# A change to a kernel

A Trainium2 kernel in raw Bass. Each change is traced through the code before it is run; then its result is given, and at the end why.

## The inputs

The reference program's inputs, by name, type and shape:

~~~text
x: float32 [4, 256, 128]
ctx_768: float32 [4, 256, 96]
mask_BxS2_bk0: bool [4, 256]
g_xattn: float32 [1]
g_ffn: float32 [1]
L0_xattn_ln_x_g: float32 [96]
L0_xattn_ln_x_b: float32 [96]
L0_xattn_ln_l_g: float32 [128]
L0_xattn_ln_l_b: float32 [128]
L0_xattn_qn_g: float32 [64]
L0_xattn_kn_g: float32 [64]
L0_xattn_Wq: float32 [128, 128]
L0_xattn_Wkv: float32 [256, 96]
L0_xattn_Wlkv: float32 [256, 128]
L0_xattn_Wo: float32 [128, 128]
L0_xattn_bo: float32 [128]
L0_ffn_expert_sel: float32 [32, 128]
L0_ffn_keys: float32 [32, 128, 64]
L0_ffn_values: float32 [32, 64, 128]
~~~

## The kernel

This version passes the check below. Parts that the changes do not touch are left out, as marked.

~~~python
from contextlib import ExitStack
import numpy as np
import concourse.bass as bass
from concourse import mybir
P = 128
ALU = mybir.AluOpType
ACT = mybir.ActivationFunctionType
F32 = mybir.dt.float32
F32R = mybir.dt.float32r
BF16 = mybir.dt.bfloat16
U8 = mybir.dt.uint8
B, S, D, DC = 4, 256, 128, 96
HEADS, DH = 2, 64
E, F = 32, 64
TOP = 4
SH = 97
EC = E * F // P
NT = B * S // P
BT = S // P
KT = 2 * BT
HALF = 2
HB = B // HALF
HT = NT // HALF
HN = HT * P
G = 6
GR = G - HEADS
NR = KT * HEADS + BT * HEADS
LN_EPS = 1e-5
RMS_EPS = 1e-8
BIG = 2.0 ** 100
# ... lines 31 to 36 stand in the diff
V_LG, V_LB, V_CG, V_CB, V_QG, V_KG, V_GX, V_GF = range(8)
A_COLS = A_VEC + 8
B_WO, B_SEL = 0, HEADS * WOA
# ... lines 40 to 79 stand in the diff
        def sb(name, shape, dt=F32):
            return ctx.enter_context(nc.sbuf_tensor(name, shape, dt))
        def sem(name):
            return ctx.enter_context(nc.semaphore(name))
        x = sb("x", [P, NT, D])
        cx = sb("cx", [P, NT, DC])
        wa = sb("wa", [P, A_COLS])
        wb = sb("wb", [P, B_COLS])
        mask_u8 = sb("mask_u8", [P, B, S], U8)
        keys = sb("keys", [P, EC * P])
        values = sb("values", [P, EC * P])
        ident = sb("ident", [P, P])
        ident_b = sb("ident_b", [P, P], BF16)
        expand = sb("expand", [3 * E, EC * P], BF16)
        shift_l = sb("shift_l", [SH, B, KT * P], BF16)
        shift_r = sb("shift_r", [SH, B, S], BF16)
        mask_b = sb("mask_b", [P, B, KT * P], BF16)
        k_hi, k_lo = sb("k_hi", [P, EC * P], F32R), sb("k_lo", [P, EC * P], F32R)
        v_hi, v_lo = sb("v_hi", [P, EC * P], F32R), sb("v_lo", [P, EC * P], F32R)
        sel_hi, sel_lo = sb("sel_hi", [P, E], F32R), sb("sel_lo", [P, E], F32R)
        tanh_g = sb("tanh_g", [P, 2])
        bn_in = sb("bn_in", [P, HALF, 2 * HT, 6])
        mv_in = sb("mv_in", [P, HALF, 2 * HT, 2])
        var_in = sb("var_in", [P, HALF, 2 * HT])
# ... lines 104 to 110 stand in the diff
        sq = sb("sq", [P, B, NR, DH])
        ss = sb("ss", [P, B, NR])
        ms = sb("ms", [P, B, NR])
        ln_qk = sb("ln_qk", [P, HALF, HB * NR])
        rs_qk = sb("rs_qk", [P, HALF, 4, HB * NR])
        qk = sq
        kT_hi, kT_lo = sb("kT_hi", [P, B, KT * P], F32R), sb("kT_lo", [P, B, KT * P], F32R)
        qT_hi, qT_lo = sb("qT_hi", [P, B, S], F32R), sb("qT_lo", [P, B, S], F32R)
        gq = sb("gq", [P, 1])
        junk = sb("junk", [P, 2, KT * P], BF16)
        mx = sb("mx", [P, B, BT, HEADS])
        shift_c = sb("shift_c", [P, B, BT, SH], BF16)
        prob = sb("prob", [P, 2, KT, S])
        oT = sb("oT", [DH + 1, 2, HEADS, S])
        rsum = sb("rsum", [P, NT, HEADS])
        rsum_g = sb("rsum_g", [P, NT, HEADS])
        x_mid0 = sb("x_mid0", [P, NT, D])
        x_mid = sb("x_mid", [P, NT, D])
# ... lines 129 to 133 left out
        xm = xn
        xm_hi, xm_lo = sb("xm_hi", [P, HALF, HN], F32R), sb("xm_lo", [P, HALF, HN], F32R)
        logit = sb("logit", [P, NT, E + 8])
# ... lines 137 to 152 stand in the diff
        H_BANK, G_BANK, ACC_BANK = (0, 1), 2, (3, 7)
        in_x = [sem(f"in_x{h}") for h in range(HALF)]
        in_cx = [sem(f"in_cx{h}") for h in range(HALF)]
        in_wa, in_wb, in_mask = sem("in_wa"), sem("in_wb"), sem("in_mask")
        in_keys, in_values = sem("in_keys"), sem("in_values")
        out_done = sem("out_done")
# ... lines 159 to 167 stand in the diff
        ms_ready, qk_ready = sem("ms_ready"), sem("qk_ready")
        qk_lo_ready = sem("qk_lo_ready")
        max_taken, mx_ready, shift_set = sem("max_taken"), sem("mx_ready"), sem("shift_set")
        mid_ready, var_mid_ready, xm_ready, xm_lo_ready = sem("mid_ready"), sem("var_mid_ready"), sem("xm_ready"), sem("xm_lo_ready")
# ... lines 172 to 177 stand in the diff
        prob_ready, oT_ready = sem("prob_ready"), sem("oT_ready")
        xm_hi_ready, exp_ready, gateT_ready = sem("xm_hi_ready"), sem("exp_ready"), sem("gateT_ready")
        relu_ready, yT_ready = sem("relu_ready"), sem("yT_ready")
        inT_done, proj_done, qkT_done = sem("inT_done"), sem("proj_done"), sem("qkT_done")
        max_done, mxT_done, score_done = sem("max_done"), sem("mxT_done"), sem("score_done")
        attend_done, out_done_pe, xmT_done = sem("attend_done"), sem("out_done_pe"), sem("xmT_done")
        logit_done, gateT_done = sem("logit_done"), sem("gateT_done")
        up_done, spread_done, down_done, resT_done = sem("up_done"), sem("spread_done"), sem("down_done"), sem("resT_done")
        def vec(v):
            return wa[:, A_VEC + v:A_VEC + v + 1]
        block = ctx.enter_context(nc.Block())
        @block.sync
        def _(sp):
            for h in range(HALF):
                t = slice(HT * h, HT * h + HT)
                sp.dma_start(x[:, t, :], x_in[:, t, :]).then_inc(in_x[h], 16)
                sp.dma_start(cx[:, t, :], ctx_in[:, t, :]).then_inc(in_cx[h], 16)
                if h == 0:
                    sp.dma_start(wa[:, :], wa_in).then_inc(in_wa, 16)
                    sp.dma_start(mask_u8[:, :, :].rearrange("p b s -> p (b s)"),
                                 mask_in.to_broadcast([P, B * S])).then_inc(in_mask, 16)
            sp.dma_start(wb[:, :], wb_in).then_inc(in_wb, 16)
            sp.dma_start(keys[:, :], keys_in).then_inc(in_keys, 16)
            sp.dma_start(values[:, :], values_in).then_inc(in_values, 16)
            for h in range(HALF):
                t = slice(HT * h, HT * h + HT)
# ... lines 204 to 207 left out
        def _(pool):
            pool.memset(ident[:, :], 0.0).then_inc(ident_zero, 1)
            pool.wait_ge(ident_zero, 1)
            pool.affine_select(out=ident[:, :], in_=ident[:, :], compare_op=ALU.not_equal, fill=1.0, base=0,
# ... lines 212 to 218 stand in the diff
            pool.memset(shift_c[:, :, :, 32:SH:64], 1.0).then_inc(shift_ready, 1)
            pool.memset(ident_b[:, :], 0.0).then_inc(ident_zero, 1)
            pool.wait_ge(ident_zero, 2)
            pool.affine_select(out=ident_b[:, :], in_=ident_b[:, :], compare_op=ALU.not_equal, fill=1.0, base=0,
# ... lines 223 to 261 stand in the diff
            def then(ins):
                steps[0] += 1
                ins.then_inc(dve_step, 1)
                dve.wait_ge(dve_step, steps[0])
            def newton(y, v, w):
# ... lines 267 to 273 stand in the diff
                dve.wait_ge(in_cx[h], 16)
                for j in range(HT):
                    last = dve.bn_stats(bn_in[:, h, HT + j, :], cx[:, HT * h + j, :])
                then(last)
                for j in range(2 * HT):
                    last = dve.bn_aggr(mv_in[:, h, j, :], bn_in[:, h, j, :])
                then(last)
# ... lines 281 to 286 stand in the diff
                for j in range(HT):
                    last = dve.tensor_scalar(xn[:, HT * h + j, :], x[:, HT * h + j, :], mv_in[:, h, j, 0:1],
                                             rs_in[:, h, 3, j:j + 1], ALU.subtract, ALU.mult)
                    last = dve.tensor_scalar(cn[:, HT * h + j, :], cx[:, HT * h + j, :], mv_in[:, h, HT + j, 0:1],
                                             rs_in[:, h, 3, HT + j:HT + j + 1], ALU.subtract, ALU.mult)
                    last.then_inc(xn_ready, 1)
                if h == 0:
# ... lines 294 to 310 stand in the diff
                dve.tensor_scalar(ms[:, bb, :], ss[:, bb, :], 1.0 / DH, RMS_EPS * RMS_EPS, ALU.mult, ALU.max).then_inc(ms_ready, 1)
                dve.wait_ge(ms_ready, h + 1)
                dve.wait_ge(y0_qk, h + 1)
                newton(rs_qk[:, h, 0, :], ms[:, bb, :].rearrange("p b r -> p (b r)"), rs_qk[:, h, :, :])
                for b in range(HB * h, HB * h + HB):
                    r0 = NR * (b - HB * h)
                    for lo, hi, src, n in ((0, KT * HEADS, proj[:, b, :, 2:4, 0:DH], KT),
                                           (KT * HEADS, NR, proj[:, b, BT:, 0:2, 0:DH], BT)):
                        r = rs_qk[:, h, 3, r0 + lo:r0 + hi].rearrange("p (t a) -> p t a", t=n).unsqueeze(3)
                        dve.tensor_tensor(qk[:, b, lo:hi, :].rearrange("p (t a) d -> p t a d", t=n), src,
                                          r.to_broadcast([P, n, HEADS, DH]), ALU.mult).then_inc(qk_ready, 1)
            def turn_qk(h):
                for b in range(HB * h, HB * h + HB):
                    dve.wait_ge(qk_hi_ready, 2 * b + 1)
                    dve.scalar_tensor_tensor(kT_lo[:, b, :], bank[4 * h + 2 * (b % HB)][:, :], vec(V_KG),
                                             kT_hi[:, b, :].bitcast(F32), ALU.mult, ALU.subtract).then_inc(qk_lo_ready, 1)
# ... lines 327 to 342 stand in the diff
                dve.tensor_scalar(shift_c[:, bb, :, 0:SH:DH], mx[:, bb, :, :], -1.0, None, ALU.mult).then_inc(mx_ready, 1)
            def turn_max(h):
                for b in range(HB * h, HB * h + HB):
                    dve.wait_ge(mxT_done, b + 1)
                    dve.tensor_copy(shift_r[:, b, :], bank[4 * h + b % HB][0:SH, :].bitcast(BF16)[:, 0:S]).then_inc(shift_set, 1)
            def out_proj(b):
# ... lines 349 to 364 stand in the diff
                    last = dve.bn_stats(bn_mid[:, h, j, :], x_mid[:, HT * h + j, :])
                then(last)
                for j in range(HT):
                    last = dve.bn_aggr(mv_mid[:, h, j, :], bn_mid[:, h, j, :])
                then(last)
                dve.tensor_scalar(var_mid[:, h, :], mv_mid[:, h, :, 1], LN_EPS, None, ALU.add).then_inc(var_mid_ready, 1)
# ... lines 371 to 373 left out
                for j in range(HT):
                    dve.tensor_scalar(xm[:, HT * h + j, :], x_mid[:, HT * h + j, :], mv_mid[:, h, j, 0:1],
                                      rs_mid[:, h, 3, j:j + 1], ALU.subtract, ALU.mult).then_inc(xm_ready, 1)
                if h == 0:
                    dve.wait_ge(in_wb, 16)
                    dve.tensor_copy(sel_hi[:, :], wb[:, B_SEL:B_SEL + E]).then_inc(sel_ready, 1)
                    dve.wait_ge(sel_ready, 1)
                    dve.tensor_tensor(sel_lo[:, :], wb[:, B_SEL:B_SEL + E], sel_hi[:, :].bitcast(F32),
                                      ALU.subtract).then_inc(sel_ready, 1)
            def turn_mid(h):
                dve.wait_ge(xm_hi_ready, h + 1)
                dve.tensor_tensor(xm_lo[:, h, :], bank[4 * h + 2][:, :], xm_hi[:, h, :].bitcast(F32),
                                  ALU.subtract).then_inc(xm_lo_ready, 1)
            def select(h):
                t = slice(HT * h, HT * h + HT)
# ... lines 389 to 392 left out
                dve.tensor_scalar(logit[:, t, 0:E], bank[4 * h + 3][:, 0:HT * E].rearrange("p (t e) -> p t e", t=HT),
                                  SATURATED, None, ALU.min).then_inc(logit_ready, 1)
                dve.wait_ge(logit_ready, h + 1)
                for j in tiles:
                    last = dve.max(top[:, j, :], logit[:, j, 0:E])
                then(last)
                then(dve.tensor_copy(want[:, t, 0:TOP], top[:, t, 0:TOP]))
                for j in tiles:
                    last = dve.match_replace(left[:, j, :], want[:, j, :], logit[:, j, :], SENTINEL)
                dve.wait_ge(exp_ready, h + 1)
                then(dve.tensor_scalar(one_e[:, t, :], exp_l[:, t, :], 1.0, None, ALU.add))
# ... lines 404 to 424 stand in the diff
                dve.wait_ge(resT_done, h + 1)
# ... lines 426 to 432 stand in the diff
                if stage in run:
                    run[stage](at)
        @block.scalar
        def _(act):
            steps = [0]
            def start_rsqrt(y0, ln, v, ready):
                steps[0] += 1
# ... lines 440 to 446 stand in the diff
                    act.preload_act_table_set("natural_log_exp_and_others")
                act.wait_ge(var_ready, h + 1)
                start_rsqrt(rs_in[:, h, 0, :], ln_in[:, h, :], var_in[:, h, :], y0_in)
            def turn_in(h):
                for b in range(HB * h, HB * h + HB):
                    bk = bank[4 * h + b % HB]
# ... lines 453 to 470 stand in the diff
                start_rsqrt(rs_qk[:, h, 0, :], ln_qk[:, h, :], ms[:, bb, :].rearrange("p b r -> p (b r)"), y0_qk)
            def turn_qk(h):
                if h == 0:
                    act.wait_ge(gq_ready, 1)
                for b in range(HB * h, HB * h + HB):
                    act.wait_ge(qkT_done, 2 * b + 1)
                    act.activation(kT_hi[:, b, :], bank[4 * h + 2 * (b % HB)][:, :], ACT.Copy, scale=vec(V_KG)).then_inc(qk_hi_ready, 1)
                    act.wait_ge(qkT_done, 2 * b + 2)
                    act.activation(qT_hi[:, b, :], bank[4 * h + 2 * (b % HB) + 1][:, 0:S], ACT.Copy, scale=gq[:, :]).then_inc(qk_hi_ready, 1)
            def weights(b, a):
                h, n = b // HB, HEADS * b + a
                for i in range(2):
# ... lines 483 to 485 left out
                    act.activation(prob[:, n % 2, 2 * i:2 * i + 2, :], bank[4 * h + 2 + i][:, :].rearrange("p (t s) -> p t s", t=2),
                                   ACT.Exp).then_inc(prob_ready, 1)
            def attend(b, a):
                h, n = b // HB, HEADS * b + a
                act.wait_ge(attend_done, n + 1)
                if b >= 2:
                    act.wait_ge(out_done_pe, BT * (b - 1))
                act.activation(oT[:, b % 2, a, :], bank[4 * h + a][0:DH + 1, 0:S], ACT.Copy).then_inc(oT_ready, 1)
            def norm_mid(h):
                act.wait_ge(var_mid_ready, h + 1)
                start_rsqrt(rs_mid[:, h, 0, :], ln_mid[:, h, :], var_mid[:, h, :], y0_mid)
            def turn_mid(h):
                act.wait_ge(xmT_done, h + 1)
# ... lines 499 to 504 stand in the diff
                act.wait_ge(gateT_done, h + 1)
                act.activation(gateT[:, h, :], bank[4 * h][0:3 * E, :].bitcast(BF16)[:, 0:HN], ACT.Copy).then_inc(gateT_ready, 1)
            def up(h, c):
                n = EC * h + c
                act.wait_ge(up_done, n + 1)
# ... lines 510 to 519 stand in the diff
            for stage, at in SCHEDULE:
                if stage in run:
                    run[stage](at)
        @block.tensor
        def _(pe):
# ... lines 525 to 529 left out
            def turn_in(h):
                if h == 0:
                    pe.wait_ge(ident_ready, 1)
                for b in range(HB * h, HB * h + HB):
                    bk = bank[4 * h + b % HB]
                    pe.wait_ge(xn_ready, BT * (b + 1))
                    for t in range(BT):
                        pe.transpose(bk[:, P * t:P * t + P], xn[:, BT * b + t, :], ident[:, :])
# ... lines 538 to 564 stand in the diff
                    pe.wait_ge(qk_ready, 2 * (b + 1))
                    for kind, tiles, first in ((0, KT, 0), (1, BT, KT)):
                        bk = bank[4 * h + 2 * (b % HB) + kind]
                        for t in range(tiles):
# ... lines 569 to 585 stand in the diff
                pe.wait_ge(mx_ready, h + 1)
                for b in range(HB * h, HB * h + HB):
                    bk = bank[4 * h + b % HB][0:SH, :].bitcast(BF16)
                    for t in range(BT):
                        last = pe.transpose(bk[:, P * t:P * t + P], shift_c[:, b, t, :], ident_b[:, :])
                    last.then_inc(mxT_done, 1)
# ... lines 592 to 598 stand in the diff
                for i in range(2):
                    bk = bank[4 * h + 2 + i]
                    if (b % HB, a) != (0, 0):
                        pe.wait_ge(prob_ready, 2 * (n - 1) + i + 1)
                    for t in range(2 * i, 2 * i + 2):
                        o = bk[:, S * (t % 2):S * (t % 2) + S]
                        keys_t = slice(P * t, P * t + P)
                        pe.matmul(o, shift_l[DH * a:DH * a + 33, b, keys_t], shift_r[DH * a:DH * a + 33, b, :], start=True, stop=False)
                        last = product(o, (kT_hi[rows, b, keys_t], kT_lo[rows, b, keys_t]),
                                       (qT_hi[rows, b, :], qT_lo[rows, b, :]), False, True)
                    last.then_inc(score_done, 1)
            def attend(b, a):
                h, n = b // HB, HEADS * b + a
                if n == 0:
                    pe.wait_ge(ones_ready, B)
                if b % HB:
                    pe.wait_ge(mid_ready, BT * b)
                pe.wait_ge(prob_ready, 2 * n + 2)
                for t in range(KT):
                    last = pe.matmul(bank[4 * h + a][0:DH + 1, 0:S], proj[:, b, t, 4 + a, :], prob[:, n % 2, t, :],
                                     start=(t == 0), stop=(t == KT - 1))
                last.then_inc(attend_done, 1)
            def out_proj(b):
# ... lines 622 to 624 left out
                pe.wait_ge(oT_ready, HEADS * (b + 1))
# ... lines 626 to 630 left out
            def turn_mid(h):
                pe.wait_ge(prob_ready, 2 * HEADS * HB * (h + 1))
                for j in range(HT * h, HT * h + HT):
                    pe.wait_ge(xm_ready, j + 1)
                    t = j - HT * h
                    last = pe.transpose(bank[4 * h + 2][:, P * t:P * t + P], xm[:, j, :], ident[:, :])
                last.then_inc(xmT_done, 1)
            def select(h):
# ... lines 639 to 642 left out
                for t in range(HT):
                    tt = slice(P * t, P * t + P)
                    last = product(bank[4 * h + 3][:, E * t:E * t + E], (xm_hi[:, h, tt], xm_lo[:, h, tt]),
                                   (sel_hi[:, :], sel_lo[:, :]), True, True)
                last.then_inc(logit_done, 1)
            def turn_gates(h):
                pe.wait_ge(gates_ready, h + 1)
                bk = bank[4 * h][0:3 * E, :].bitcast(BF16)
                for t in range(HT):
                    src = gate_p[:, HT * h + t, :, :].rearrange("p i e -> p (i e)")
                    last = pe.transpose(bk[:, P * t:P * t + P], src, ident_b[:, :])
                last.then_inc(gateT_done, 1)
            def up(h, c):
# ... lines 656 to 662 stand in the diff
                if n >= 2:
                    pe.wait_ge(relu_ready, n - 1)
                product(bank[H_BANK[n % 2]][:, :], (k_hi[:, cc], k_lo[:, cc]), (xm_hi[:, h, :], xm_lo[:, h, :]),
                        True, True).then_inc(up_done, 1)
                if n >= 1:
                    pe.wait_ge(hid_ready, n)
                pe.matmul(bank[G_BANK][:, :], expand[:, cc], gateT[:, h, :], start=True, stop=True).then_inc(spread_done, 1)
            def down(h, c):
# ... lines 671 to 681 stand in the diff
                for t in range(HT):
                    last = pe.transpose(bank[ACC_BANK[h]][:, P * t:P * t + P], yT[:, h, P * t:P * t + P], ident[:, :])
                last.then_inc(resT_done, 1)
            run = {"turn_in": turn_in, "project": project, "turn_qk": turn_qk, "row_max": row_max, "turn_max": turn_max,
                   "weights": lambda at: weights(*at), "attend": lambda at: attend(*at), "out_proj": out_proj,
                   "turn_mid": turn_mid, "select": select, "turn_gates": turn_gates,
                   "up": lambda at: up(*at), "down": lambda at: down(*at), "finish": finish}
            for stage, at in SCHEDULE:
                if stage in run:
                    run[stage](at)
def kernel(**inputs):
# ... lines 693 to 696 left out
    def tiles(t):
        return np.ascontiguousarray(t.reshape(NT, P, t.shape[-1]).transpose(1, 0, 2))
    wa = np.zeros((P, A_COLS), f32)
    wa[:, 0:P] = a["L0_xattn_Wq"].T
    wa[:, P:A_CTX] = a["L0_xattn_Wlkv"].T
    wa[0:DC, A_CTX:A_VEC] = a["L0_xattn_Wkv"].T
    wa[:, A_VEC + V_LG] = a["L0_xattn_ln_l_g"]
# ... lines 704 to 732 left out
~~~

## The check

Each version is built for the chip and then run in the instruction-level simulator with its race detector on. The run must end, and the outputs must be finite and agree with the reference within bounds. A version can fail by a data race, a semaphore race, a deadlock, NaN or inf, wrong values, a read of memory that it has not written, or a refusal by the build. The simulator fills memory that was never written with NaN and refuses most reads of bytes that still belong to an earlier tile.

## Change 1, to the kernel above

~~~diff
--- before.py
+++ after.py
@@ -31,6 +31,7 @@
 SATURATED = 16.6355323
 SENTINEL = -3.0e38
 TAKEN = -1.0e38
+LAG, FIRST_UP, PACE, PACE1, DOWN_LAG = 4.05, 17.5, 0.8, 1, 2
 WOA = D + 1
 A_LAT, A_CTX = 0, G * DH
 A_VEC = A_CTX + 4 * DH
@@ -40,40 +41,39 @@
 B_COLS = B_SEL + E
 def schedule():
     def attention(h):
-        yield ("norm_in", h)
-        yield ("turn_in", h)
-        yield ("project", h)
-        yield ("norm_qk", h)
-        yield ("turn_qk", h)
-        yield ("row_max", h)
-        yield ("turn_max", h)
-        pairs = [(b, a) for b in range(HB * h, HB * h + HB) for a in range(HEADS)]
-        for n, (b, a) in enumerate(pairs):
-            yield ("weights", (b, a))
-            if n:
-                yield ("attend", pairs[n - 1])
-            if n >= HEADS and n % HEADS == 0:
-                yield ("out_proj", b - 1)
-        yield ("attend", pairs[-1])
-        yield ("out_proj", pairs[-1][0])
-        yield ("norm_mid", h)
-        yield ("turn_mid", h)
-        yield ("select", h)
-        yield ("turn_gates", h)
+        b0 = HB * h
+        units = [(b, a) for b in range(b0, b0 + HB) for a in range(HEADS)]
+        yield 0, "stats_in", h
+        yield 1, "norm_in", h
+        yield 2, "turn_in", h
+        yield 3, "project", b0
+        yield 3.5, "project", b0 + 1
+        yield 4, "norm_qk", h
+        yield 5, "turn_qk", h
+        yield 6, "row_max", b0
+        yield 6.5, "row_max", b0 + 1
+        yield 7, "turn_max", h
+        for n, unit in enumerate(units):
+            yield 8 + n, "weights", unit
+            yield 9.2 + n, "attend", unit
+        yield 11.5, "out_proj", b0
+        yield 13.5, "out_proj", b0 + 1
+        yield 14, "norm_mid", h
+        yield 15, "turn_mid", h
+        yield 16, "select", h
+        yield 17, "turn_gates", h
     def experts(h):
         for c in range(EC):
-            yield ("up", (h, c))
-            if c:
-                yield ("down", (h, c - 1))
-        yield ("down", (h, EC - 1))
-        yield ("finish", h)
-    first, second = list(attention(0)), list(attention(1))
-    fill = list(experts(0))
-    order = first
-    while second or fill:
-        order += fill[:1] + second[:1]
-        fill, second = fill[1:], second[1:]
-    return order + list(experts(1))
+            yield c, "up", (h, c)
+            yield c + 1.1, "split", (h, c)
+            yield c + DOWN_LAG + 0.2, "down", (h, c)
+        yield EC + DOWN_LAG, "finish", h
+    places = [(p, 0, s, a) for p, s, a in attention(0)]
+    places += [(p + LAG, 1, s, a) for p, s, a in attention(1)]
+    places += [(5.5, 3, "split_keys", 0), (7.5, 3, "split_values", 0)]
+    places += [(FIRST_UP + PACE * p, 2, s, a) for p, s, a in experts(0)]
+    places += [(FIRST_UP + PACE * EC + PACE1 * p, 2, s, a) for p, s, a in experts(1)]
+    return [(s, a) for _, _, s, a in sorted(places, key=lambda e: e[:2])]
 def gated_block(nc, x_in, ctx_in, wa_in, wb_in, mask_in, keys_in, values_in, out):
     SCHEDULE = schedule()
     with ExitStack() as ctx:
@@ -104,7 +104,7 @@
         ln_in = sb("ln_in", [P, HALF, 2 * HT])
         rs_in = sb("rs_in", [P, HALF, 4, 2 * HT])
         xn = sb("xn", [P, NT, D])
-        cn = sb("cn", [P, NT, DC])
+        cn = cx
         xnT = sb("xnT", [P, B, S])
         cnT = sb("cnT", [DC, B, S])
         proj = sb("proj", [P, B, KT, G, DH + 1])
@@ -137,16 +137,16 @@
         top = sb("top", [P, NT, 8])
         want = sb("want", [P, NT, 8])
         left = sb("left", [P, NT, E + 8])
-        exp_l = sb("exp_l", [P, NT, E])
-        one_e = sb("one_e", [P, NT, E])
+        exp_l = keys[:, 3 * HN:3 * HN + NT * E].rearrange("p (t e) -> p t e", t=NT)
+        one_e = keys[:, 3 * HN + NT * E:4 * HN].rearrange("p (t e) -> p t e", t=NT)
         sig = sb("sig", [P, NT, E])
         gate = sb("gate", [P, NT, E])
-        gate_r = sb("gate_r", [P, 2, NT, E])
+        gate_r = sb("gate_r", [P, NT, E])
         gate_p = sb("gate_p", [P, NT, 3, E], BF16)
         gateT = sb("gateT", [3 * E, HALF, HN], BF16)
-        relu = keys[:, 0:2 * HN].rearrange("p (i n) -> p i n", i=2)
-        hid = keys[:, 2 * HN:4 * HN].rearrange("p (i n) -> p i n", i=2)
-        hid_hi, hid_lo = sb("hid_hi", [P, 2, HN], F32R), sb("hid_lo", [P, 2, HN], F32R)
+        relu = sb("relu", [P, 2, HN])
+        hid = keys[:, 0:3 * HN].rearrange("p (i n) -> p i n", i=3)
+        hid_hi, hid_lo = sb("hid_hi", [P, 3, HN], F32R), sb("hid_lo", [P, 3, HN], F32R)
         yT = xn[:, :, :].rearrange("p (h t) d -> p h (t d)", h=HALF)
         res = x_mid0
         bank = [ctx.enter_context(nc.psum_tensor(f"bank{i}", [P, 512], F32)) for i in range(8)]
@@ -159,9 +159,7 @@
         ident_zero, ident_ready, ident_b_ready = sem("ident_zero"), sem("ident_ready"), sem("ident_b_ready")
         ones_ready, zeros_ready, shift_ready, expand_ready = sem("ones_ready"), sem("zeros_ready"), sem("shift_ready"), sem("expand_ready")
         sentinels_ready = sem("sentinels_ready")
-        split_w = sem("split_w")
-        squares_ready = sem("squares_ready")
-        hid_hi_ready = sem("hid_hi_ready")
+        split_lo = sem("split_lo")
         dve_step = sem("dve_step")
         gq_ready, mask_ready, sel_ready = sem("gq_ready"), sem("mask_ready"), sem("sel_ready")
         var_ready, xn_ready = sem("var_ready"), sem("xn_ready")
@@ -172,6 +170,7 @@
         logit_ready, gates_ready = sem("logit_ready"), sem("gates_ready")
         hid_ready, hid_lo_ready = sem("hid_ready"), sem("hid_lo_ready")
         res_ready = sem("res_ready")
+        split_hi, squares_ready, hid_hi_ready = sem("split_hi"), sem("squares_ready"), sem("hid_hi_ready")
         tanh_ready, act_step = sem("tanh_ready"), sem("act_step")
         y0_in, y0_qk, y0_mid = sem("y0_in"), sem("y0_qk"), sem("y0_mid")
         inT_ready, proj_ready, qk_hi_ready = sem("inT_ready"), sem("proj_ready"), sem("qk_hi_ready")
@@ -212,7 +211,7 @@
                                pattern=[[-1, P]], channel_multiplier=1).then_inc(ident_ready, 1)
             for b in range(B):
                 pool.memset(proj[:, b, :, G - HEADS:G, DH:DH + 1], 1.0).then_inc(ones_ready, 1)
-            pool.memset(shift_l[:, :, :], 0.0).then_inc(zeros_ready, 1)
+            pool.memset(shift_l[:, :, :], 1.0).then_inc(zeros_ready, 1)
             pool.memset(mask_b[:, :, S:], 0.0).then_inc(zeros_ready, 1)
             pool.memset(shift_c[:, :, :, :], 0.0).then_inc(zeros_ready, 1)
             pool.wait_ge(zeros_ready, 3)
@@ -223,39 +222,16 @@
                                pattern=[[-1, P]], channel_multiplier=1).then_inc(ident_b_ready, 1)
             pool.memset(logit[:, :, E:], SENTINEL).then_inc(sentinels_ready, 1)
             pool.memset(want[:, :, TOP:], SENTINEL).then_inc(sentinels_ready, 1)
-            def squares(h):
-                for b in range(HB * h, HB * h + HB):
-                    pool.wait_ge(proj_ready, 3 * (b + 1))
-                    kk = proj[:, b, :, 2:4, 0:DH]
-                    qq = proj[:, b, BT:, 0:2, 0:DH]
-                    pool.tensor_tensor(sq[:, b, 0:KT * HEADS, :].rearrange("p (t a) d -> p t a d", t=KT), kk, kk,
-                                       ALU.mult).then_inc(squares_ready, 1)
-                    pool.tensor_tensor(sq[:, b, KT * HEADS:, :].rearrange("p (t a) d -> p t a d", t=BT), qq, qq,
-                                       ALU.mult).then_inc(squares_ready, 1)
-            def hidden_hi(h, c):
-                n = EC * h + c
-                pool.wait_ge(hid_ready, n + 1)
-                if n >= 2:
-                    pool.wait_ge(down_done, n - 1)
-                pool.tensor_scalar(hid_hi[:, n % 2, :], hid[:, n % 2, :], 1.0, None, ALU.mult).then_inc(hid_hi_ready, 1)
             def background():
                 pool.memset(expand[:, :], 0.0).then_inc(expand_ready, 1)
                 for i in range(3):
                     pool.wait_ge(expand_ready, i + 1)
                     pool.affine_select(out=expand[:, :], in_=expand[:, :], compare_op=ALU.not_equal, fill=1.0,
                                        base=-E * i, pattern=[[-1, E], [0, F]], channel_multiplier=1).then_inc(expand_ready, 1)
-                for src, hi, lo, arrived in ((keys, k_hi, k_lo, in_keys), (values, v_hi, v_lo, in_values)):
-                    pool.wait_ge(arrived, 16)
-                    pool.tensor_scalar(hi[:, :], src[:, :], 1.0, None, ALU.mult).then_inc(split_w, 1)
-                    pool.wait_ge(split_w, 1 if hi is k_hi else 3)
-                    pool.tensor_tensor(lo[:, :], src[:, :], hi[:, :].bitcast(F32), ALU.subtract).then_inc(split_w, 1)
-            for stage, at in SCHEDULE:
-                if stage == "norm_qk":
-                    squares(at)
-                    if at == 0:
-                        background()
-                if stage == "up":
-                    hidden_hi(*at)
+                for n, (src, hi, lo) in enumerate(((keys, k_hi, k_lo), (values, v_hi, v_lo))):
+                    pool.wait_ge(split_hi, n + 1)
+                    pool.tensor_tensor(lo[:, :], src[:, :], hi[:, :].bitcast(F32), ALU.subtract).then_inc(split_lo, 1)
+            background()
         @block.vector
         def _(dve):
             steps = [0]
@@ -267,7 +243,7 @@
                 then(dve.scalar_tensor_tensor(w[:, 1, :], y, -0.5, y, ALU.mult, ALU.mult))
                 then(dve.tensor_tensor(w[:, 2, :], w[:, 1, :], v, ALU.mult))
                 then(dve.scalar_tensor_tensor(w[:, 3, :], w[:, 2, :], 1.5, y, ALU.add, ALU.mult))
-            def norm_in(h):
+            def stats_in(h):
                 dve.wait_ge(in_x[h], 16)
                 for j in range(HT):
                     dve.bn_stats(bn_in[:, h, j, :], x[:, HT * h + j, :])
@@ -281,6 +257,7 @@
                 dve.tensor_scalar(var_in[:, h, 0:HT], mv_in[:, h, 0:HT, 1], 1.0 + LN_EPS, LN_EPS * LN_EPS,
                                   ALU.mult, ALU.add)
                 dve.tensor_scalar(var_in[:, h, HT:], mv_in[:, h, HT:, 1], LN_EPS, None, ALU.add).then_inc(var_ready, 1)
+            def norm_in(h):
                 dve.wait_ge(var_ready, h + 1)
                 dve.wait_ge(y0_in, h + 1)
                 newton(rs_in[:, h, 0, :], var_in[:, h, :], rs_in[:, h, :, :])
@@ -294,17 +271,15 @@
                     dve.wait_ge(in_mask, 16)
                     dve.wait_ge(zeros_ready, 3)
                     dve.tensor_scalar(mask_b[:, :, 0:S], mask_u8[:, :, :], BIG, -BIG, ALU.mult, ALU.add).then_inc(mask_ready, 1)
-                    for a in range(HEADS):
-                        one, row = DH * a, DH * a + 32
-                        dve.memset(shift_l[one:one + 1, :, :], 1.0).then_inc(mask_ready, 1)
-                        dve.tensor_scalar(shift_l[row:row + 1, :, 0:S], mask_u8[row:row + 1, :, :], BIG, -BIG,
-                                          ALU.mult, ALU.add).then_inc(mask_ready, 1)
+                    dve.wait_ge(mask_ready, 1)
+                    for row in range(32, SH, DH):
+                        dve.tensor_copy(shift_l[row:row + 1, :, :], mask_b[row:row + 1, :, :]).then_inc(mask_ready, 1)
                     dve.wait_ge(in_wa, 16)
                     dve.tensor_scalar(gq[:, :], vec(V_QG), float(DH) ** -0.5, None, ALU.mult).then_inc(gq_ready, 1)
                     dve.wait_ge(gq_ready, 1)
             def norm_qk(h):
                 for b in range(HB * h, HB * h + HB):
-                    dve.wait_ge(squares_ready, 2 * (b + 1))
+                    dve.wait_ge(squares_ready, 3 * (b + 1))
                     last = dve.tensor_reduce(ss[:, b, :], sq[:, b, :, :], mybir.AxisListType.X, ALU.add)
                 then(last)
                 bb = slice(HB * h, HB * h + HB)
@@ -327,16 +302,18 @@
                     dve.wait_ge(qk_hi_ready, 2 * b + 2)
                     dve.scalar_tensor_tensor(qT_lo[:, b, :], bank[4 * h + 2 * (b % HB) + 1][:, 0:S], gq[:, :],
                                              qT_hi[:, b, :].bitcast(F32), ALU.mult, ALU.subtract).then_inc(qk_lo_ready, 1)
-            def row_max(h):
-                for b in range(HB * h, HB * h + HB):
-                    for i in range(BT * HEADS):
-                        n = BT * HEADS * b + i
-                        dve.wait_ge(max_done, n + 1)
-                        if n >= 2:
-                            dve.wait_ge(max_taken, n - 1)
-                        dve.tensor_tensor_reduce(junk[:, n % 2, :], bank[4 * h + i][:, :], mask_b[:, b, :], 1.0, SENTINEL,
-                                                 ALU.add, ALU.max, mx[:, b, i // HEADS, i % HEADS:i % HEADS + 1]).then_inc(max_taken, 1)
-                dve.wait_ge(max_taken, BT * HEADS * HB * (h + 1))
+            def row_max(b):
+                h = b // HB
+                for i in range(BT * HEADS):
+                    n = BT * HEADS * b + i
+                    dve.wait_ge(max_done, n + 1)
+                    if n >= 2:
+                        dve.wait_ge(max_taken, n - 1)
+                    dve.tensor_tensor_reduce(junk[:, n % 2, :], bank[4 * h + i][:, :], mask_b[:, b, :], 1.0, SENTINEL,
+                                             ALU.add, ALU.max, mx[:, b, i // HEADS, i % HEADS:i % HEADS + 1]).then_inc(max_taken, 1)
+                if b % HB < HB - 1:
+                    return
+                dve.wait_ge(max_taken, BT * HEADS * (b + 1))
                 bb = slice(HB * h, HB * h + HB)
                 if h == 0:
                     dve.wait_ge(shift_ready, 1)
@@ -349,16 +326,23 @@
                 h = b // HB
                 for t in range(BT):
                     j = BT * b + t
-                    bk = bank[4 * h + t]
                     dve.wait_ge(out_done_pe, j + 1)
-                    then(dve.reciprocal(rsum[:, j, :], bk[:, 0:2 * WOA].rearrange("p (a n) -> p a n", a=HEADS)[:, :, D]))
-                    if j == 0:
-                        dve.wait_ge(tanh_ready, 1)
-                    then(dve.tensor_scalar(rsum_g[:, j, :], rsum[:, j, :], tanh_g[:, 0:1], None, ALU.mult))
-                    then(dve.scalar_tensor_tensor(x_mid0[:, j, :], bk[:, 0:D], rsum_g[:, j, 0:1], x[:, j, :],
-                                                  ALU.mult, ALU.add))
-                    dve.scalar_tensor_tensor(x_mid[:, j, :], bk[:, WOA:WOA + D], rsum_g[:, j, 1:2], x_mid0[:, j, :],
-                                             ALU.mult, ALU.add).then_inc(mid_ready, 1)
+                    last = dve.reciprocal(rsum[:, j, :],
+                                          bank[4 * h + t][:, 0:2 * WOA].rearrange("p (a n) -> p a n", a=HEADS)[:, :, D])
+                then(last)
+                if b == 0:
+                    dve.wait_ge(tanh_ready, 1)
+                then(dve.tensor_scalar(rsum_g[:, BT * b:BT * b + BT, :], rsum[:, BT * b:BT * b + BT, :], tanh_g[:, 0:1],
+                                       None, ALU.mult))
+                for t in range(BT):
+                    j = BT * b + t
+                    last = dve.scalar_tensor_tensor(x_mid0[:, j, :], bank[4 * h + t][:, 0:D], rsum_g[:, j, 0:1],
+                                                    x[:, j, :], ALU.mult, ALU.add)
+                then(last)
+                for t in range(BT):
+                    j = BT * b + t
+                    dve.scalar_tensor_tensor(x_mid[:, j, :], bank[4 * h + t][:, WOA:WOA + D], rsum_g[:, j, 1:2],
+                                             x_mid0[:, j, :], ALU.mult, ALU.add).then_inc(mid_ready, 1)
             def norm_mid(h):
                 dve.wait_ge(mid_ready, HT * (h + 1))
                 for j in range(HT):
@@ -404,21 +388,24 @@
                 then(dve.reciprocal(sig[:, t, :], one_e[:, t, :]))
                 then(dve.scalar_tensor_tensor(gate[:, t, :], left[:, t, 0:E], TAKEN, sig[:, t, :], ALU.is_lt, ALU.mult))
                 then(dve.tensor_copy(gate_p[:, t, 0, :], gate[:, t, :]))
-                then(dve.tensor_tensor(gate_r[:, 0, t, :], gate[:, t, :], gate_p[:, t, 0, :], ALU.subtract))
-                then(dve.tensor_copy(gate_p[:, t, 1, :], gate_r[:, 0, t, :]))
-                dve.tensor_tensor(gate_p[:, t, 2, :], gate_r[:, 0, t, :], gate_p[:, t, 1, :], ALU.subtract).then_inc(gates_ready, 1)
+                then(dve.tensor_tensor(gate_r[:, t, :], gate[:, t, :], gate_p[:, t, 0, :], ALU.subtract))
+                then(dve.tensor_copy(gate_p[:, t, 1, :], gate_r[:, t, :]))
+                dve.tensor_tensor(gate_p[:, t, 2, :], gate_r[:, t, :], gate_p[:, t, 1, :], ALU.subtract).then_inc(gates_ready, 1)
             def up(h, c):
                 n = EC * h + c
                 dve.wait_ge(relu_ready, n + 1)
                 dve.wait_ge(spread_done, n + 1)
-                if n >= 2:
-                    dve.wait_ge(hid_hi_ready, n - 1)
-                    dve.wait_ge(hid_lo_ready, n - 1)
-                dve.tensor_tensor(hid[:, n % 2, :], bank[G_BANK][:, :], relu[:, n % 2, :], ALU.mult).then_inc(hid_ready, 1)
+                if n >= 3:
+                    dve.wait_ge(hid_hi_ready, n - 2)
+                    dve.wait_ge(hid_lo_ready, n - 2)
+                dve.tensor_tensor(hid[:, n % 3, :], bank[G_BANK][:, :], relu[:, n % 2, :], ALU.mult).then_inc(hid_ready, 1)
+            def split(h, c):
+                n = EC * h + c
+                dve.wait_ge(hid_ready, n + 1)
                 dve.wait_ge(hid_hi_ready, n + 1)
-                if n >= 2:
-                    dve.wait_ge(down_done, n - 1)
-                dve.tensor_tensor(hid_lo[:, n % 2, :], hid[:, n % 2, :], hid_hi[:, n % 2, :].bitcast(F32),
+                if n >= 3:
+                    dve.wait_ge(down_done, n - 2)
+                dve.tensor_tensor(hid_lo[:, n % 3, :], hid[:, n % 3, :], hid_hi[:, n % 3, :].bitcast(F32),
                                   ALU.subtract).then_inc(hid_lo_ready, 1)
             def finish(h):
                 t = slice(HT * h, HT * h + HT)
@@ -426,7 +413,8 @@
                 dve.scalar_tensor_tensor(res[:, t, :].rearrange("p t d -> p (t d)"), bank[ACC_BANK[h]][:, :],
                                          tanh_g[:, 1:2], x_mid[:, t, :].rearrange("p t d -> p (t d)"),
                                          ALU.mult, ALU.add).then_inc(res_ready, 1)
-            run = {"norm_in": norm_in, "norm_qk": norm_qk, "turn_qk": turn_qk, "row_max": row_max, "turn_max": turn_max,
+            run = {"stats_in": stats_in, "norm_in": norm_in, "norm_qk": norm_qk, "turn_qk": turn_qk,
+                   "row_max": row_max, "turn_max": turn_max, "split": lambda at: split(*at),
                    "out_proj": out_proj, "norm_mid": norm_mid, "turn_mid": turn_mid, "select": select,
                    "up": lambda at: up(*at), "finish": finish}
             for stage, at in SCHEDULE:
@@ -440,7 +428,7 @@
                 act.activation(ln, v, ACT.Ln).then_inc(act_step, 1)
                 act.wait_ge(act_step, steps[0])
                 act.activation(y0, ln, ACT.Exp, scale=-0.5).then_inc(ready, 1)
-            def norm_in(h):
+            def stats_in(h):
                 if h == 0:
                     act.wait_ge(in_wa, 16)
                     act.activation(tanh_g[:, :], wa[:, A_VEC + V_GX:A_VEC + V_GF + 1], ACT.Tanh).then_inc(tanh_ready, 1)
@@ -453,18 +441,27 @@
                     act.wait_ge(inT_done, b + 1)
                     act.activation(xnT[:, b, :], bk[:, 0:S], ACT.Identity, bias=vec(V_LB), scale=vec(V_LG)).then_inc(inT_ready, 1)
                     act.activation(cnT[:, b, :], bk[0:DC, S:2 * S], ACT.Identity, bias=vec(V_CB)[0:DC], scale=vec(V_CG)[0:DC]).then_inc(inT_ready, 1)
-            def project(h):
-                for b in range(HB * h, HB * h + HB):
-                    for i in range(3):
-                        n = 3 * b + i
-                        bk = bank[4 * h + (n - 3 * HB * h + 2) % 4]
-                        act.wait_ge(proj_done, n + 1)
-                        if i < BT:
-                            src = bk[:, 0:G * DH].rearrange("p (g d) -> p g d", g=G)
-                            act.activation(proj[:, b, BT + i, :, 0:DH], src, ACT.Copy).then_inc(proj_ready, 1)
-                        else:
-                            src = bk[:, :].rearrange("p (t g d) -> p t g d", t=BT, g=4)
-                            act.activation(proj[:, b, 0:BT, 2:G, 0:DH], src, ACT.Copy).then_inc(proj_ready, 1)
+            def project(b):
+                h = b // HB
+                for i in range(3):
+                    n = 3 * b + i
+                    bk = bank[4 * h + (n - 3 * HB * h + 2) % 4]
+                    act.wait_ge(proj_done, n + 1)
+                    if i < BT:
+                        src = bk[:, 0:G * DH].rearrange("p (g d) -> p g d", g=G)
+                        dst = proj[:, b, BT + i, :, 0:DH]
+                        act.activation(sq[:, b, HEADS * (BT + i):HEADS * (BT + i + 1), :], src[:, 2:4, :], ACT.Square)
+                        act.activation(sq[:, b, HEADS * (KT + i):HEADS * (KT + i + 1), :], src[:, 0:2, :],
+                                       ACT.Square).then_inc(squares_ready, 1)
+                    else:
+                        src = bk[:, :].rearrange("p (t g d) -> p t g d", t=BT, g=4)
+                        dst = proj[:, b, 0:BT, 2:G, 0:DH]
+                        act.activation(sq[:, b, 0:HEADS * BT, :].rearrange("p (t a) d -> p t a d", t=BT), src[:, :, 0:2, :],
+                                       ACT.Square).then_inc(squares_ready, 1)
+                    act.activation(dst, src, ACT.Copy).then_inc(proj_ready, 1)
+            def split_weights(n, src, hi, arrived):
+                act.wait_ge(arrived, 16)
+                act.activation(hi[:, :], src[:, :], ACT.Copy).then_inc(split_hi, 1)
             def norm_qk(h):
                 act.wait_ge(ms_ready, h + 1)
                 bb = slice(HB * h, HB * h + HB)
@@ -499,6 +496,8 @@
                 act.activation(xm_hi[:, h, :], bank[4 * h + 2][:, :], ACT.Copy).then_inc(xm_hi_ready, 1)
             def select(h):
                 t = slice(HT * h, HT * h + HT)
+                if h == 0:
+                    act.wait_ge(split_lo, 1)
                 act.wait_ge(logit_ready, h + 1)
                 act.activation(exp_l[:, t, :], logit[:, t, 0:E], ACT.Exp, scale=-1.0).then_inc(exp_ready, 1)
             def turn_gates(h):
@@ -510,10 +509,18 @@
                 if n >= 2:
                     act.wait_ge(hid_ready, n - 1)
                 act.activation(relu[:, n % 2, :], bank[H_BANK[n % 2]][:, :], ACT.Relu).then_inc(relu_ready, 1)
+            def split(h, c):
+                n = EC * h + c
+                act.wait_ge(hid_ready, n + 1)
+                if n >= 3:
+                    act.wait_ge(down_done, n - 2)
+                act.activation(hid_hi[:, n % 3, :], hid[:, n % 3, :], ACT.Copy).then_inc(hid_hi_ready, 1)
             def finish(h):
                 act.wait_ge(down_done, EC * (h + 1))
                 act.activation(yT[:, h, :], bank[ACC_BANK[h]][:, :], ACT.Copy).then_inc(yT_ready, 1)
-            run = {"norm_in": norm_in, "turn_in": turn_in, "project": project, "norm_qk": norm_qk, "turn_qk": turn_qk,
+            run = {"stats_in": stats_in, "turn_in": turn_in, "project": project, "norm_qk": norm_qk, "turn_qk": turn_qk,
+                   "split_keys": lambda at: split_weights(0, keys, k_hi, in_keys),
+                   "split_values": lambda at: split_weights(1, values, v_hi, in_values), "split": lambda at: split(*at),
                    "weights": lambda at: weights(*at), "attend": lambda at: attend(*at), "norm_mid": norm_mid,
                    "turn_mid": turn_mid, "select": select, "turn_gates": turn_gates,
                    "up": lambda at: up(*at), "finish": finish}
@@ -538,27 +545,29 @@
                     for t in range(BT):
                         last = pe.transpose(bk[0:DC, S + P * t:S + P * t + P], cn[:, BT * b + t, :], ident[:, :])
                     last.then_inc(inT_done, 1)
-            def project(h):
-                if h == 0:
+            def project(b):
+                h = b // HB
+                if b == 0:
                     pe.wait_ge(in_wa, 16)
-                for b in range(HB * h, HB * h + HB):
-                    for i in range(3):
-                        n = 3 * b + i
-                        k = n - 3 * HB * h
-                        bk = bank[4 * h + (k + 2) % 4]
-                        pe.wait_ge(inT_ready, 2 * (b + 1))
-                        if k == 3:
-                            pe.wait_ge(inT_ready, 2 * (HB * h + 2))
-                        if k >= 4:
-                            pe.wait_ge(proj_ready, n - 3)
-                        if i < BT:
-                            last = pe.matmul(bk[:, 0:G * DH], xnT[:, b, P * i:P * i + P], wa[:, A_LAT:A_LAT + G * DH],
-                                             start=True, stop=True)
-                        else:
-                            for t in range(BT):
-                                last = pe.matmul(bk[:, 4 * DH * t:4 * DH * (t + 1)], cnT[:, b, P * t:P * t + P],
-                                                 wa[0:DC, A_CTX:A_CTX + 4 * DH], start=True, stop=True)
-                        last.then_inc(proj_done, 1)
+                for i in range(3):
+                    n = 3 * b + i
+                    k = n - 3 * HB * h
+                    bk = bank[4 * h + (k + 2) % 4]
+                    pe.wait_ge(inT_ready, 2 * (b + 1))
+                    if k == 2:
+                        pe.wait_ge(inT_ready, 2 * (HB * h + 1))
+                    if k == 3:
+                        pe.wait_ge(inT_ready, 2 * (HB * h + 2))
+                    if k >= 4:
+                        pe.wait_ge(proj_ready, n - 3)
+                    if i < BT:
+                        last = pe.matmul(bk[:, 0:G * DH], xnT[:, b, P * i:P * i + P], wa[:, A_LAT:A_LAT + G * DH],
+                                         start=True, stop=True)
+                    else:
+                        for t in range(BT):
+                            last = pe.matmul(bk[:, 4 * DH * t:4 * DH * (t + 1)], cnT[:, b, P * t:P * t + P],
+                                             wa[0:DC, A_CTX:A_CTX + 4 * DH], start=True, stop=True)
+                    last.then_inc(proj_done, 1)
             def turn_qk(h):
                 pe.wait_ge(proj_ready, 3 * HB * (h + 1))
                 for b in range(HB * h, HB * h + HB):
@@ -569,17 +578,18 @@
                             src = qk[:, b, HEADS * (first + t):HEADS * (first + t + 1), :].rearrange("p a d -> p (a d)")
                             last = pe.transpose(bk[:, P * t:P * t + P], src, ident[:, :])
                         last.then_inc(qkT_done, 1)
-            def row_max(h):
-                pe.wait_ge(qk_lo_ready, 2 * HB * (h + 1))
-                pe.wait_ge(qk_hi_ready, 2 * HB * (h + 1))
-                for b in range(HB * h, HB * h + HB):
-                    for i in range(BT * HEADS):
-                        n, t, a = BT * HEADS * b + i, i // HEADS, i % HEADS
-                        if b % HB:
-                            pe.wait_ge(max_taken, n - BT * HEADS + 1)
-                        rows = slice(DH * a, DH * a + DH)
-                        pe.matmul(bank[4 * h + i][:, :], qT_hi[rows, b, P * t:P * t + P], kT_hi[rows, b, :],
-                                  start=True, stop=True).then_inc(max_done, 1)
+            def row_max(b):
+                h = b // HB
+                if b % HB == 0:
+                    pe.wait_ge(qk_lo_ready, 2 * HB * (h + 1))
+                    pe.wait_ge(qk_hi_ready, 2 * HB * (h + 1))
+                for i in range(BT * HEADS):
+                    n, t, a = BT * HEADS * b + i, i // HEADS, i % HEADS
+                    if b % HB:
+                        pe.wait_ge(max_taken, n - BT * HEADS + 1)
+                    rows = slice(DH * a, DH * a + DH)
+                    pe.matmul(bank[4 * h + i][:, :], qT_hi[rows, b, P * t:P * t + P], kT_hi[rows, b, :],
+                              start=True, stop=True).then_inc(max_done, 1)
             def turn_max(h):
                 if h == 0:
                     pe.wait_ge(ident_b_ready, 1)
@@ -592,7 +602,7 @@
             def weights(b, a):
                 h, n = b // HB, HEADS * b + a
                 if n == 0:
-                    pe.wait_ge(mask_ready, 1 + 2 * HEADS)
+                    pe.wait_ge(mask_ready, 1 + HEADS)
                 if (b % HB, a) == (0, 0):
                     pe.wait_ge(shift_set, HB * (h + 1))
                 rows = slice(DH * a, DH * a + DH)
@@ -656,7 +666,7 @@
                 n = EC * h + c
                 cc = slice(P * c, P * c + P)
                 if n == 0:
-                    pe.wait_ge(split_w, 2)
+                    pe.wait_ge(split_lo, 1)
                     pe.wait_ge(expand_ready, 4)
                 if c == 0:
                     pe.wait_ge(gateT_ready, h + 1)
@@ -671,11 +681,11 @@
                 n = EC * h + c
                 cc = slice(P * c, P * c + P)
                 if n == 0:
-                    pe.wait_ge(split_w, 4)
+                    pe.wait_ge(split_lo, 2)
                 pe.wait_ge(hid_hi_ready, n + 1)
                 pe.wait_ge(hid_lo_ready, n + 1)
                 last = product(bank[ACC_BANK[h]][:, :], (v_hi[:, cc], v_lo[:, cc]),
-                               (hid_hi[:, n % 2, :], hid_lo[:, n % 2, :]), c == 0, c == EC - 1)
+                               (hid_hi[:, n % 3, :], hid_lo[:, n % 3, :]), c == 0, c == EC - 1)
                 last.then_inc(down_done, 1)
             def finish(h):
                 pe.wait_ge(yT_ready, h + 1)
~~~

### Trace

1. The hunks, in the diff's order.
- Constants: `LAG, FIRST_UP, PACE, PACE1, DOWN_LAG` are added.
- `schedule()`: numbered places are sorted into one order. New stages are `stats_in`, `split`, `split_keys` and `split_values`; `project` and `row_max` now take b.
- `cn = cx`: normalisation in place.
- Buffers: `exp_l` and `one_e` move into `keys`, `gate_r` loses a slot, `relu` gets its own buffer, and `hid`, `hid_hi`, `hid_lo` get three slots.
- Semaphores: `split_w` goes; `split_lo` and `split_hi` arrive.
- Pool: `shift_l` is filled with 1.0, squares and `hidden_hi` go, and only the low weight halves stay.
- Vector: `stats_in` is separated, the mask rows are copied, `squares_ready` counts 3 per b, `row_max` is per b, `out_proj` is reordered, and `split` is new.
- Scalar: Square activations in `project`, plus `split_weights`, `split` and a `split_lo` wait in `select`.
- Tensor: `project` and `row_max` per b, new wait counts, and `n % 3` slots.

2. Sizes: EC = 32·64/128 = 16, so `keys` has 2048 columns; HN = 512, NT·E = 256. `hid` takes columns 0 to 1535, `exp_l` 1536 to 1791, `one_e` 1792 to 2047. The parts do not overlap and fill the tensor exactly.

3. Can `exp_l` overwrite `keys` before the split has read them? Scalar reads `keys` into `k_hi` and increments `split_hi`. Pool waits `split_hi, n + 1`, reads `src` and `hi`, then increments `split_lo`. Scalar `select(0)` has `act.wait_ge(split_lo, 1)`. `one_e` follows `exp_ready`, and `hid` follows `spread_done`, which follows PE's own `split_lo` wait. Closed.

4. `cn = cx`: `bn_stats` reads `cx`, and `then(last)` waits for it before the aggregation and the in-place `tensor_scalar`. Input and output are identical patterns, not partial overlaps. Closed.

5. `shift_l`: rows 0 to 31 are now all ones where only row 0 was. `shift_c` is zero in columns 1 to 31, with -max in 0 and 1.0 in 32, so the extra products are zero. Rows 32 and 96 are copied from `mask_b`, whose columns from S on are zero. `mask_ready` reaches 1 + 2 = 3, which is what PE waits for. Closed.

6. Squares: rows `HEADS * (BT + i)` are 4 and 6, and rows `HEADS * (KT + i)` are 8 and 10; the context square fills 0 to 3. All 12 rows are covered, and the count per b is 3. Does Vector read `proj` too early, now that `squares_ready` precedes the Copy? The `qk` multiply comes after `dve.wait_ge(y0_qk, h + 1)`. That increment is on an Exp which Scalar issues after both projects of the half. The Trainium skill states that ScalarE's queue is strict FIFO. GpSimd is no longer in this path; Square reads PSUM on ScalarE, which the skill allows.

7. `project` on PE: for k = 0 to 5 the banks are 2, 3, 0, 1, 2, 3 (plus 4h). Banks 0 and 1 were used by `turn_in`; the `inT_ready` waits at k = 2 and 3 cover their reads. For k = 4, `proj_ready, n - 3` covers the bank 2 Copy, which stands after the Squares on the same queue.

8. Expert slots: split c is placed at c + 1.1 and down c at c + 2.2.
- At n = 3, `up` waits `hid_hi_ready` and `hid_lo_ready` ≥ 1, which are split 0, already earlier in the order.
- Split 3 waits `down_done` ≥ 1; down 0 stands earlier.
- At the join, up(1,0) is at 17.5 + 12.8 = 30.3 and needs split 13, at 28.78.
- Split(1,0) at 31.4 needs down 13, at 29.66.
- `finish(0)` at 31.9 follows down(0,15) at 31.26.

These waits all look backwards in the order.

9. The new order inside attention must be tested the same way, since every compute queue that follows the schedule takes its stages from the one sorted list. For h = 0, `units` is (0,0), (0,1), (1,0), (1,1). `yield 8 + n, "weights", unit` gives 8, 9, 10, 11. `yield 9.2 + n, "attend", unit` gives 9.2, 10.2, 11.2, 12.2. `yield 11.5, "out_proj", b0` gives out_proj(0) at 11.5, and out_proj(1) stands at 13.5. PE's order for these stages is therefore weights(0,0), weights(0,1), attend(0,0), weights(1,0), attend(0,1), weights(1,1), attend(1,0), out_proj(0), attend(1,1), out_proj(1). Entries of h = 1 fall between, which does not alter this relative order.

10. Does attend(1,0) wait on anything out_proj(0) makes? PE's `attend`, unchanged, has `if b % HB: pe.wait_ge(mid_ready, BT * b)`. With b = 1 and HB = 2 the condition holds and the wait is for `mid_ready` ≥ 2. The printed increments of `mid_ready` are in Vector's `out_proj`, on the `x_mid` writes. Out_proj(0) gives the first two of them.

11. Can Vector's out_proj(0) run without PE's? It begins with `dve.wait_ge(out_done_pe, j + 1)`, j = 0. By its name and use, `out_done_pe` is signalled by PE's `out_proj`, whose last lines are left out. PE's out_proj(0) sits at 11.5, behind attend(1,0) at 11.2, and PE is stopped at the `mid_ready` wait. Vector waits for PE at `out_done_pe`, and PE waits for Vector at `mid_ready`.

12. Did the old order have the same shape? It yielded weights(1,0), attend(0,1), then out_proj(0) at n = 2, and attend(1,0) only at n = 3. The wait was satisfied there. The Vector change in `out_proj` groups the reciprocals and batches the gains, but still starts with the same `out_done_pe` wait and leaves the `mid_ready` increments last. It offers no other way out. The wait also has a purpose: attend(1,0) writes bank 0, which out_proj(0) reads through `bank[4 * h + t]` with t = 0.

13. Could something fail before this point? Up to 11.2 the traced stages are projection, squares, row maxima, the weight split and the first scores. Row maxima per b keep the `max_taken` counts: b = 1 on PE waits n - 3, and Vector's final wait is 8 for h = 0. No unordered access or bad operand appeared among them.

14. Forecast. The cycle PE attend(1,0) → `mid_ready` ≥ 2 → Vector out_proj(0) → `out_done_pe` ≥ 1 → PE out_proj(0), queued behind attend(1,0), follows from fixed queue order and holds on every schedule. It occurs in the first half, before the expert stages. The only unseen part is where PE increments `out_done_pe`. The buffer aliasing, slot rotation and new counts close. The run is expected to hang.

Verdict before the run: it deadlocks (chance of passing: 3 in 100).

### Result

The version deadlocked.

~~~text
DeadlockException: Deadlock detected!
simulate(): machine quiescent with 8 timeline(s) still parked — deadlock:
  Core 0: PE waits for DVE, DVE waits for PE.
  Core 0: PE is stuck at I-1330 (EventSemaphore, just before kernel.py:628): mid_ready (Sem131) is 0 and must be >= 2. DVE I-315 (TensorScalarPtr, kernel.py:344) would add 1, but comes 6 instructions after I-305, where DVE is stuck; 7 more instructions would add to it.
  Core 0: DVE is stuck at I-305 (Reciprocal, kernel.py:330): out_done_pe (Sem165) is 0 and must be >= 1. PE I-1338 (Matmult, kernel.py:638) would add 1, but comes 7 instructions after I-1330, where PE is stuck; 7 more instructions would add to it.
  Core 0: SP is stuck at I-62 (DMACopy, kernel.py:204): res_ready (Sem139) is 0 and must be >= 1. DVE I-616 (TensorScalarPtr, kernel.py:413) would add 1, but comes 187 instructions after I-305, where DVE is stuck; 1 more instruction would add to it.
  Core 0: ACT is stuck at I-870 (Activation, kernel.py:490): attend_done (Sem164) is 2 and must be >= 3. PE I-1334 (Matmult, kernel.py:628) would add 1, but comes 4 instructions after I-1330, where PE is stuck; 5 more instructions would add to it.
  Core 0: PL is stuck at I-1890 (EventSemaphore, just after kernel.py:233): barrier_Pool_Activation_PE_DVE_SP_gather (Sem96) is 0 and must be >= 4. ACT I-1881 (Drain, just after kernel.py:520) would add 1, but comes 159 instructions after I-870, where ACT is stuck; 3 more instructions would add to it.
~~~

## Trying a fix

Steps 9 to 11 found it: PE holds at `mid_ready` 0 of 2, DVE at `out_done_pe` 0 of 1. `yield 11.5, "out_proj", b0` follows attend(b0+1, 0) at 11.2. A place between 10.2 and 11 restores the old order in both halves and keeps the bank guard.

~~~diff
--- before.py
+++ after.py
@@ -57,5 +57,5 @@
             yield 8 + n, "weights", unit
             yield 9.2 + n, "attend", unit
-        yield 11.5, "out_proj", b0
+        yield 10.5, "out_proj", b0
         yield 13.5, "out_proj", b0 + 1
         yield 14, "norm_mid", h
~~~

PE now runs attend(0,1), out_proj(0), weights(1,1), attend(1,0), so `mid_ready` can reach 2 first. In the second half, out_proj(2) at 14.55 precedes attend(3,0) at 15.25 and follows out_proj(1) at 13.5, keeping the counts in order. No count or space changes. The risk is a later fault hidden by the hang, in the expert slots, the `keys` aliases or left-out waits; the printed ones close. Chance of passing: 90 in 100.

The patched version passed the check.

The pass confirms that the new place cures the deadlock in both halves and shows no second fault behind it; the patched version was not run on a chip. All waits stay. It orders slightly more than needed: `out_proj` b0 now also precedes the last `weights` of its half, at 11, whereas a place between 11 and 11.2 would leave those scores ahead of it.

## Why change 1 failed

The deciding rule comes from code and message: a queue cannot pass its own wait to reach the work that feeds it. Before the change `out_proj` 0 was yielded at n = 2 and `attend` (1,0) only at n = 3, which protected the wait. A chip would hang too: the Trainium skill gives each engine its own instruction stream and names unsatisfiable semaphore waits as a cause of hangs.

The trace in hindsight. The forecast was right, and steps 9 to 11 decided it. Recounted: places 10.2, 11.2 and 11.5, the 12 square rows, banks 2, 3, 0, 1, 2, 3, and 30.3, 28.78, 31.4, 29.66, 31.9, 31.26 all hold. Step 11 took the `out_done_pe` increment from left-out lines "by its name and use"; the message confirms that it comes from PE. The simulator pass of the patched version settles that the remaining changes raise no check failure, which agrees with the closures of steps 2 to 8; it proves nothing about a chip.

To carry over. When a schedule becomes sorted numeric places, expand them into each engine's order and check, for every wait on an engine, old or new, that any work of that same engine which its producer needs, directly or through other engines, stands before the wait.
